# A change to a kernel

A Trainium2 kernel in raw Bass. Each change is traced through the code before it is run; then its result is given, and at the end why.

## The inputs

From the reference program:

~~~python
kernel_name = 'mk_early_fusion_embed_d1_tok_img768_r4_24fd2d'
~~~

The reference program's inputs, by name, type and shape:

~~~text
x: float32 [64, 3, 84, 84]
x_txt: int32 [64, 32]
L0_tok_w0: float32 [12, 3, 3, 3]
L0_tok_s0: float32 [12]
L0_tok_b0: float32 [12]
L0_tok_wdw: float32 [588, 1, 3, 3]
L0_tok_sdw: float32 [588]
L0_tok_bdw: float32 [588]
L0_tok_wpw: float32 [588, 12, 1, 1]
L0_tok_spw: float32 [588]
L0_tok_bpw: float32 [588]
L0_tok_w1: float32 [48, 12, 4, 4]
L0_tok_s1: float32 [48]
L0_tok_b1: float32 [48]
L0_tok_w2: float32 [48, 48, 2, 2]
L0_tok_s2: float32 [48]
L0_tok_b2: float32 [48]
L0_tok_w3: float32 [192, 48, 2, 2]
L0_tok_s3: float32 [192]
L0_tok_b3: float32 [192]
L0_txt_embedding: float32 [50257, 192]
L0_txt_pos_encoding: float32 [1, 512, 192]
L0_txt_ln_g: float32 [4, 192]
L0_txt_ln_b: float32 [4, 192]
L0_txt_in_w: float32 [4, 576, 192]
L0_txt_conv_w: float32 [4, 288, 1, 3]
L0_txt_dt_w: float32 [4, 288, 288]
L0_txt_dt_b: float32 [4, 288]
L0_txt_out_w: float32 [4, 192, 288]
L0_txt_layer_scale: float32 [4, 192]
L0_txt_final_g: float32 [192]
L0_txt_final_b: float32 [192]
L0_attn_W_qkv: float32 [192, 4608]
L0_attn_b_qkv: float32 [4608]
L0_attn_W_proj: float32 [1536, 192]
L0_attn_b_proj: float32 [192]
L0_ffn_Wr: float32 [8, 192]
L0_ffn_Wi: float32 [8, 768, 192]
L0_ffn_bi: float32 [8, 768]
L0_ffn_Wo: float32 [8, 192, 768]
L0_ffn_bo: float32 [8, 192]
~~~

## The kernel

This version passes the check below. Parts that the changes do not touch are left out, as marked.

~~~python
from contextlib import ExitStack
import concourse.bass as bass
from concourse import mybir
F32 = mybir.dt.float32
F32R = mybir.dt.float32r
BF16 = mybir.dt.bfloat16
I32 = mybir.dt.int32
U32 = mybir.dt.uint32
ALU = mybir.AluOpType
ACT = mybir.ActivationFunctionType
AX_X = mybir.AxisListType.X
BATCH = 64
D = 192
HALF = D // 2
TEXT_LEN = 32
IMG_LEN = 25
SEQ = IMG_LEN + TEXT_LEN
TOKENS = BATCH * SEQ
EPS = 1e-5
LN2 = 0.6931471805599453
LAYERS = 4
# ... lines 22 to 25 left out
def text_stage(nc, io, wait_carrier):
# ... lines 27 to 33 left out
    IN, C = 2 * DI_CHUNKS, DI_CHUNKS
    with ExitStack() as ctx:
        def sb(name, shape, dt=F32):
            return ctx.enter_context(nc.sbuf_tensor("txt_sb_" + name, shape, dt))
        def ps(name, shape):
            return ctx.enter_context(nc.psum_tensor("txt_ps_" + name, shape, F32))
        def sem(name):
            return ctx.enter_context(nc.semaphore("txt_" + name))
# ... lines 42 to 48 left out
        taps = sb("taps", [HALF, LAYERS, C, 3])
# ... lines 50 to 74 left out
        const_loaded = sem("const_loaded")
# ... lines 76 to 103 left out
        scaled = sem("scaled")
        final_ready = sem("final_ready")
        h_stored = sem("h_stored")
# ... lines 107 to 402 left out
HEADS = 8
TILES = TOKENS // PAIR
SCALING = float(D) ** 0.5
def attention_stage(nc, io, rows, wait_carrier):
    GB = 4
    GT = GB * SEQ
# ... lines 409 to 411 left out
    BLOCKS = 2 * HEADS // 2 * 3
# ... lines 413 to 415 left out
    STAGES = 3
    PART = 4
# ... lines 418 to 421 left out
    BIG, SMALL = 128, D - 128
    PIECES_AT = ((0,), (1, 2), (3,), (4, 5))
    with ExitStack() as ctx:
        def sb(name, shape, dt=F32):
            return ctx.enter_context(nc.sbuf_tensor("att_sb_" + name, shape, dt))
        def ps(name, shape):
            return ctx.enter_context(nc.psum_tensor("att_ps_" + name, shape, F32))
        def sem(name):
            return ctx.enter_context(nc.semaphore("att_" + name))
# ... lines 431 to 469 left out
        const_loaded = sem("const_loaded")
# ... lines 471 to 645 left out
        def _(pe):
# ... lines 647 to 671 left out
            def project_values(group, piece):
# ... lines 673 to 679 left out
                mm.then_inc(v_done, 1)
            def scores(b, par, j):
# ... lines 682 to 688 left out
                mm.then_inc(scored, 1)
            def turn_probs(b, j):
# ... lines 691 to 696 left out
                last.then_inc(probs_turned, 1)
            def mix_values(b, j):
# ... lines 699 to 706 left out
                mm.then_inc(out_done, 1)
            def project_out(pair, pair_par):
# ... lines 709 to 715 left out
                mm.then_inc(proj_done, 1)
# ... lines 717 to 746 left out
            pe.wait_ge(const_loaded, 16 * 4)
# ... lines 748 to 762 left out
        def _(act):
# ... lines 764 to 767 left out
            def take_blocks(group, par, blocks):
                for blk in blocks:
# ... lines 770 to 777 left out
                    if third < 2:
                        act.activation(wide[:, 2 * cp + third, :], slot, ACT.Identity,
                                       bias=qk_b[:, blk:blk + 1]).then_inc(ring_read, 1)
                    else:
                        act.activation(narrow[:, 2 * cp, :], slot[0:SMALL, :], ACT.Identity,
                                       bias=qk_b[0:SMALL, blk:blk + 1])
                        act.activation(narrow[:, 2 * cp + 1, :], slot[SMALL:128, :], ACT.Identity,
                                       bias=qk_b[SMALL:128, blk:blk + 1]).then_inc(ring_read, 1)
            def take_mixed(b, pair, j):
# ... lines 787 to 793 left out
                for odd in range(2):
                    last = act.activation(outT_rest[odd * SMALL:(odd + 1) * SMALL, pair_par, :, tokens],
                                          mixed[0:SMALL, 1, odd:HEADS:2, :], ACT.Copy)
                last.then_inc(outT_ready, 1)
# ... lines 798 to 813 left out
            act.wait_ge(const_loaded, 16 * 4)
# ... lines 815 to 823 left out
        def _(dve):
# ... lines 825 to 854 left out
            def add_residual(pair, par, t):
                dve.wait_ge(proj_done, pair + 1)
                dve.tensor_tensor(h1[:, par, t, :], h1[:, par, t, :], proj_ps[:, 0:D], ALU.add).then_inc(h1_ready, 1)
# ... lines 858 to 866 left out
            def out_normalise(tile, par, t):
                dve.wait_ge(out_rstd_ready, tile + 1)
                dve.sem_inc(wait_carrier, 1)
                dve.tensor_scalar(rows[:, bass.ds(tile, 1), 0:D].rearrange("p t d -> p (t d)"), h1[:, par, t, :],
                                  out_mv[:, 0:1], out_rstd[:, 0:1], ALU.subtract, ALU.mult).then_inc(out_normed, 1)
# ... lines 872 to 886 left out
            def body(group, par, k):
                for j in range(GB):
# ... lines 889 to 914 left out
                    dve.tensor_reduce(row_sum[:], p, AX_X, ALU.add).then_inc(sum_step, 1)
                    dve.wait_ge(sum_step, b * 3 + 1)
                    dve.tensor_scalar(sum_scaled[:], row_sum[:], SCALING, None, ALU.mult).then_inc(sum_step, 1)
# ... lines 918 to 920 left out
                    dve.tensor_tensor(p, p, wide(inv_sum), ALU.mult).then_inc(probs_ready, 1)
# ... lines 922 to 929 left out
            dve.wait_ge(const_loaded, 16 * 4)
# ... lines 931 to 942 left out
            take_turned_probs(BATCH - 1)
            dve.wait_ge(h_biased, groups)
            add_residual(TILES - 1, 1, 1)
            out_statistics(TILES - 1, 1, 1)
            out_normalise(TILES - 1, 1, 1)
IMG = 84
GRID = 7
REG = IMG // GRID
C0, C1, C2 = 3, 12, 48
SETS = 10
PER_SET = 5
UNITS = 4
UI = 8
IN_ROWS = PER_SET * C0 * 3
# ... lines 957 to 962 stand in the diff
    Y0 = 2 + (REG + 2) * ROW_Y0
    RPX = REG * REG
    PIX = UI * RPX
    TAPS, SPOTS = 16, 9
    OUT = IMG // 4
    KEPT = OUT - 1
    BI = 2 * UI
# ... lines 970 to 999 stand in the diff
        def ps(name, shape):
            return ctx.enter_context(nc.psum_tensor("img_ps_" + name, shape, F32))
        def sem(name):
            return ctx.enter_context(nc.semaphore("img_" + name))
        eye = sb("eye", [128, 64])
        w0 = sb("w0", [128, 3, 64])
# ... lines 1006 to 1017 stand in the diff
        diag = sb("diag", [128, 2, 9, 64])
        acc = sb("acc", [128, ACCS, PIX])
        y1 = sb("y1", [128, 2, PIX])
        y1_pe = sb("y1_pe", [128, 2, PIX // 2])
# ... lines 1022 to 1040 stand in the diff
        dw_tap = sem("dw_tap")
        dw_done = sem("dw_done")
        y1_ready = sem("y1_ready")
        pw_done = sem("pw_done")
# ... lines 1045 to 1056 stand in the diff
            return slice(64 * h, 64 * h + 64)
        def shifted(tile, ky, kx):
            at = ky * ROW_Y0 + kx
            return tile[:, at:at + REG * ROW_Y0].rearrange("p (y g c) -> p y g c", g=UI, c=PITCH)
        def images(lanes, s, i, first, ky, kx):
            return shifted(y0[lanes, s % 2, i], ky, kx)[:, :, first:first + 2, 0:REG]
        def window(s, i, ky, kx):
            return shifted(y0[:, s % 2, i], ky, kx).rearrange("p y g c -> p (y g) c")[:, :, 0:REG]
        def by_tap(lanes, j, bank):
            return y2[lanes, 2 * j + bank].rearrange("p (d n) -> p d n", d=4)[:, :, 0:2 * REG * 3].rearrange(
# ... lines 1067 to 1074 stand in the diff
            def load_x(n):
                if n >= UNITS * SETS:
                    return
                s, i = divmod(n, UNITS)
                if n >= 2:
                    before = divmod(n - 2, UNITS)
                    sp.wait_ge(ring_filled, ring_at["conv0", before[0], before[1], 1] + 1)
# ... lines 1082 to 1088 stand in the diff
                sp.wait_ge(taps_stored[b], 32 * (s + 1))
                if s >= 1:
                    sp.wait_ge(ring_filled, ring_at["conv1", s - 1, b] + 1)
                src = io["img_taps"][b].rearrange("h (r k c) (t n) -> k c t (h r) n", k=2, c=C1 // 2, t=TAPS)
                for k in range(2):
                    sp.dma_start(cols[:, b, k], src[k].rearrange("c t r n -> (c t) r n")).then_inc(cols_loaded[b], 16)
# ... lines 1095 to 1111 stand in the diff
                at = UNITS * (s + 1) + 2
                load_x(at)
                load_x(at + 1)
                if s >= 1:
                    store_taps(s - 1, 0)
                load_x(at + 2)
                if s >= 1:
                    load_cols(s - 1, 0)
                if s < SETS:
                    swap(s)
                if s >= 1:
                    store_taps(s - 1, 1)
# ... lines 1124 to 1145 stand in the diff
                k = ring_at[use]
                if k >= 2:
                    pe.wait_ge(ring_emptied, k - 1)
                return ring[:, k % 2]
            def conv0(s, i):
                n = UNITS * s + i
                pe.wait_ge(x_loaded[n % 2], 32 * (n // 2 + 1))
                for j in range(2):
                    out = enter("conv0", s, i, j)
                    for dx in range(3):
                        for h, c in QUADS:
                            at = (4 * j + 2 * c) * XI
                            rows = x[64 * h:64 * h + IN_ROWS, n % 2, at:at + 2 * XI].rearrange("p (r c) -> p r c", c=REG + 2)
                            mm = pe.matmul(out[full_half(c), h, 0:2 * RPX], w0[64 * h:64 * h + IN_ROWS, dx, :],
                                           rows[:, :, dx:dx + REG], start=(dx == 0), stop=(dx == 2))
# ... lines 1161 to 1167 stand in the diff
                    for c, h in QUADS:
                        mm = pe.matmul(out[full_half(h), c, 0:2 * RPX], diag[half(c), s % 2, t, :],
# ... lines 1170 to 1180 stand in the diff
                else:
# ... lines 1182 to 1188 stand in the diff
                        else:
                            src = y1[half(c), (PE_UNIT * s + i) % 2].rearrange("p (y g c) -> p y g c", g=UI, c=REG)[:, :, at:at + 2]
                        pe.matmul(by_tap(full_half(h), j, c), w, split_x(src), start=True, stop=False)
                    for c, h in QUADS:
                        if i == PE_UNIT and c != h:
                            src = shifted(y0_swapped[half(c)], 1, 1)[:, :, 4 * j + 2 * c:4 * j + 2 * c + 2, 0:REG]
                        elif i == PE_UNIT:
                            src = images(half(c), s, i, 4 * j + 2 * c, 1, 1)
                        else:
                            src = images(half(c), s, i, 4 * j + 2 * h, 1, 1)
                        mm = pe.matmul(by_tap(full_half(h), j, c), eye[half(c), :], split_x(src), start=False, stop=True)
                mm.then_inc(pw_done, 1)
            def conv1(s, b):
                pe.wait_ge(cols_loaded[b], 32 * (s + 1))
                out = enter("conv1", s, b)
                for bank in range(2):
                    for k in range(2):
                        for side in range(2):
                            spots = cols[:, b, k, side * PER_SET:(side + 1) * PER_SET, bank * UI * SPOTS:(bank + 1) * UI * SPOTS]
# ... lines 1208 to 1255 stand in the diff
                for j in range(2):
# ... lines 1257 to 1263 stand in the diff
            def gelu_depthwise(s, i):
                m = PE_UNIT * s + i
# ... lines 1266 to 1285 stand in the diff
                    src = y2[:].rearrange("p b (d n) -> p b d n", d=4)[:, :, :, 0:2 * REG * 3].rearrange(
                        "p b d (g v w e) -> p w b d g v e", v=3, w=4, e=3)[:, dy]
                    last = act.activation(dst, src, ACT.Gelu, bias=par[:, s, P_BPW:P_BPW + 1])
                last.then_inc(taps_ready, 1)
            def take_conv1(s, b):
                k = ring_at["conv1", s, b]
                act.wait_ge(ring_filled, k + 1)
                for bank in range(2):
                    src = ring[:, k % 2, bank, 0:PER_SET * UI * SPOTS].rearrange("p (f y x) -> p f y x", y=3, x=3 * PER_SET)
                    at = b * BI + bank * UI
                    for ry in range(GRID):
                        r0, r1 = max(PER_SET * s, GRID * ry), min(PER_SET * (s + 1), GRID * (ry + 1))
                        if r0 >= r1:
                            continue
                        ny, x0 = min(3, KEPT - 3 * ry), 3 * (r0 - GRID * ry)
                        nx, from_x = min(3 * (r1 - r0), KEPT - x0), 3 * (r0 - PER_SET * s)
                        dst = z1[:, at:at + UI].rearrange("p f (y x) -> p f y x", x=KEPT)[:, :, 3 * ry:3 * ry + ny, x0:x0 + nx]
# ... lines 1303 to 1346 stand in the diff
                        m = PE_UNIT * s + i
                        out = acc[:, m % ACCS, :].rearrange("p (n c) -> p n c", c=REG)
                        w = par[:, s, P_DW + 3 * ky + kx:P_DW + 3 * ky + kx + 1]
                        src = window(s, i, ky, kx)
                        if k == 0:
                            dve.wait_ge(ring_emptied, ring_at["conv0", s, i, 1] + 1)
                            if m >= ACCS:
                                dve.wait_ge(y1_ready, m - ACCS + 1)
                            done = dve.tensor_scalar(out, src, w, None, ALU.mult)
                        else:
# ... lines 1357 to 1370 stand in the diff
ROW = D + 2
SLOT = 128
SLOTS = (2 * TOKENS + EXPERTS * (SLOT - 1)) // SLOT
REGION = TOKENS + SLOT
SPARE = EXPERTS * REGION
def routing_stage(nc, io, best, slots):
    BT = ROUTE_TILES
    NB = TILES // BT
    BE = BT * EXPERTS
    with ExitStack() as ctx:
        def sb(name, shape, dt=F32):
            return ctx.enter_context(nc.sbuf_tensor("rt_sb_" + name, shape, dt))
        def ps(name, shape):
            return ctx.enter_context(nc.psum_tensor("rt_ps_" + name, shape, F32))
        def sem(name):
            return ctx.enter_context(nc.semaphore("rt_" + name))
# ... lines 1387 to 1394 left out
        zeros = sb("zeros", [128, D])
        pad_rows = sb("pad_rows", [128, ROW])
        second = sb("second", [PAIR, TILES, ROW])
        rows = (best, second)
# ... lines 1399 to 1408 left out
        before = sb("before", [PAIR, TILES + 1, EXPERTS])
# ... lines 1410 to 1431 left out
        const_loaded = sem("const_loaded")
# ... lines 1433 to 1456 left out
        def _(sp):
            for dst, name in ((ident, "ident"), (router_w, "router_w"), (earlier, "earlier"), (token_no, "token_no"),
                              (pad_no, "pad_no"), (region_at, "region_at"), (slot_no, "slot_no")):
                sp.dma_start(dst[:], io[name]).then_inc(const_loaded, 16)
            sp.wait_ge(consts_set, 3)
            sp.dma_start(io["out"][TOKENS:TOKENS + SLOT], zeros[:]).then_inc(zeros_stored, 16)
# ... lines 1463 to 1465 left out
            for e in range(EXPERTS):
                at = sp.value_load(pad_at[0:1, e:e + 1], min_val=e * REGION, max_val=e * REGION + TOKENS)
                sp.dma_start(io["dispatch"][bass.ds(at, SLOT), :], pad_rows[:]).then_inc(pads_stored, 16)
# ... lines 1469 to 1471 left out
        def _(pool):
            pool.iota(number[:], pattern=[[1, EXPERTS]], base=0, channel_multiplier=0,
                      allow_small_or_imprecise_dtypes=True).then_inc(consts_set, 1)
            pool.memset(zeros[:], 0.0).then_inc(consts_set, 1)
            pool.memset(pad_rows[:], 0.0).then_inc(consts_set, 1)
            pool.wait_ge(consts_set, 3)
            def dispatch(b):
# ... lines 1479 to 1482 left out
                for t in range(b * BT, (b + 1) * BT):
                    for k in range(2):
                        pool.indirect_dma_start(io["dispatch"], bass.IndirectOffsetOnAxis(dest[:, k, t:t + 1], 0),
                                                rows[k][:, t, :], None).then_inc(scattered, 16)
# ... lines 1487 to 1490 left out
        def _(pe):
            pe.wait_ge(const_loaded, 16 * 7)
            def turn(t):
                if t >= 2:
                    pe.wait_ge(xnT_ready, t - 1)
                for h in range(2):
                    last = pe.transpose(turned_ps[:, t % 2, h * PAIR:(h + 1) * PAIR],
                                        best[:, t, h * HALF:(h + 1) * HALF], ident[0:PAIR, 0:PAIR])
                last.then_inc(turned, 1)
            def logits_of(t):
# ... lines 1501 to 1504 left out
                for h in range(2):
                    mm = pe.matmul(logits_ps[:, b % 2, i * EXPERTS:(i + 1) * EXPERTS], xnT[:, t % 2, h, :],
                                   router_w[:, h, :], start=(h == 0), stop=(h == 1))
                mm.then_inc(logits_done, 1)
            def count(b):
                at = slice(b * BT, (b + 1) * BT)
# ... lines 1511 to 1529 left out
        def _(act):
            def ratio_of(b):
                at = slice(b * BT, (b + 1) * BT)
                act.wait_ge(gap_ready, b + 1)
                act.activation(ratio[:, at], gap[:, at], ACT.Exp).then_inc(ratio_ready, 1)
# ... lines 1535 to 1544 left out
        def _(dve):
# ... lines 1546 to 1551 left out
            def route(b):
# ... lines 1553 to 1561 left out
                dve.tensor_tensor(gap[:, at], top[:, at, 1], top[:, at, 0], ALU.subtract).then_inc(gap_ready, 1)
# ... lines 1563 to 1570 left out
                dve.tensor_tensor(either[:, at], picked[:, 0], picked[:, 1], ALU.add).then_inc(either_ready, 1)
# ... lines 1572 to 1582 left out
                dve.tensor_tensor(place[:], place_ps[:, b % 2, 0:BE].rearrange("p (t e) -> p t e", e=EXPERTS),
                                  region_at[:], ALU.add).then_inc(place_read, 1)
# ... lines 1585 to 1591 left out
                dve.tensor_copy(dest[:, :, at], dest_f[:]).then_inc(dest_ready, 1)
            dve.memset(before[:, 0, :], 0.0).then_inc(before_ready, 1)
            dve.wait_ge(before_ready, 1)
            dve.wait_ge(consts_set, 3)
            dve.wait_ge(const_loaded, 16 * 7)
# ... lines 1597 to 1628 left out
def expert_stage(nc, io, slots, wait_carrier):
# ... lines 1630 to 1633 left out
    HB = FB // 2
    with ExitStack() as ctx:
        def sb(name, shape, dt=F32):
            return ctx.enter_context(nc.sbuf_tensor("moe_sb_" + name, shape, dt))
        def ps(name, shape):
            return ctx.enter_context(nc.psum_tensor("moe_ps_" + name, shape, F32))
        def sem(name):
            return ctx.enter_context(nc.semaphore("moe_" + name))
# ... lines 1642 to 1724 left out
        def _(pool):
            def add(s, i, k):
# ... lines 1727 to 1731 left out
                pool.indirect_dma_start(io["out"], bass.IndirectOffsetOnAxis(x[:, i, D:D + 1].bitcast(U32), 0),
                                        result[:, i % 2, :], None, compute_op=ALU.add).then_inc(added, 16)
# ... lines 1734 to 1736 left out
        def _(pe):
            def turn(s, i, k):
# ... lines 1739 to 1741 left out
                for h in range(2):
                    last = pe.transpose(turned_ps[:, i % 2, h * SLOT:(h + 1) * SLOT],
                                        x[:, i, h * HALF:(h + 1) * HALF], ident[:])
                last.then_inc(turned, 1)
            def up(s, i, k):
                pe.wait_ge(up_loaded[i % 2], use_of_pair(i, k) * 32)
                pe.wait_ge(xT_ready, s + 1)
                for b in range(2):
                    if reached(s, 2):
                        pe.wait_ge(hidden_ready, (s - 2) * FB + (b + 1) * HB)
                    for m in range(b * HB, (b + 1) * HB):
                        for h in range(2):
                            mm = pe.matmul(up_ps[:, (i % 2) * 2 + b, (m - b * HB) * SLOT:(m - b * HB + 1) * SLOT],
                                           up_w[:, i % 2, h, m * 128:(m + 1) * 128], xT[:, i % 2, h, :],
                                           start=(h == 0), stop=(h == 1))
                    mm.then_inc(up_done, 1)
            def down_of(s, i, k):
# ... lines 1759 to 1762 left out
                for m in range(FB):
                    mm = pe.matmul(down_ps[:, i % 2, 0:D], hidden[:, i % 2, m, :],
                                   down[:, i % 2, m * D:(m + 1) * D], start=(m == 0), stop=(m == FB - 1))
                mm.then_inc(down_done, 1)
# ... lines 1767 to 1787 left out
        def _(act):
            def gelu(s, i, k):
# ... lines 1790 to 1792 left out
                for m in range(FB):
                    if m % HB == 0:
                        act.wait_ge(up_done, s * 2 + (m // HB + 1))
                    act.activation(hidden[:, i % 2, m, :],
                                   up_ps[:, (i % 2) * 2 + m // HB, (m % HB) * SLOT:(m % HB + 1) * SLOT], ACT.Gelu,
                                   bias=up_b[:, i % 2, m:m + 1]).then_inc(hidden_ready, 1)
            over_slots(act, gelu)
        @block.vector
        def _(dve):
# ... lines 1802 to 1807 left out
            def weigh(s, i, k):
# ... lines 1809 to 1812 left out
                dve.tensor_tensor(biased[:, i % 2], down_ps[:, i % 2, 0:D], down[:, i % 2, FB * D:(FB + 1) * D],
                                  ALU.add).then_inc(bias_added, 1)
# ... lines 1815 to 1838 left out
def build_program(nc, io):
    with nc.semaphore("wait_carrier") as wait_carrier:
        image_stage(nc, io, wait_carrier)
        text_stage(nc, io, wait_carrier)
        with nc.sbuf_tensor("slots", [1, 3, SLOTS], I32) as slots:
            with nc.sbuf_tensor("rows", [PAIR, TILES, ROW], F32) as rows:
                attention_stage(nc, io, rows, wait_carrier)
                routing_stage(nc, io, rows, slots)
            expert_stage(nc, io, slots, wait_carrier)
def _layouts(a):
# ... lines 1849 to 1876 left out
    pw = a["L0_attn_W_proj"].reshape(HEADS, D, D)
# ... lines 1878 to 1886 left out
        for dy in range(3):
# ... lines 1888 to 1890 left out
    for i in range(UNITS):
        for h in range(2):
            for e in range(UI):
                j, c, odd = e // 4, e % 4 // 2, e % 2
                image = 32 * c + UI * i + 4 * j + 2 * h + odd if i == PE_UNIT else 32 * h + UI * i + e
                img_x[:, i, h, :, e] = patches[:, :, image]
    out["img_x"] = img_x.reshape(SETS * UNITS, 2, IN_ROWS, UI * XI)
    w0 = np.zeros((2, 64, 3, 64), f)
    for r in range(PER_SET):
        w0[:, r * 9:(r + 1) * 9, :, r * C1:(r + 1) * C1] = a["L0_tok_w0"].transpose(1, 2, 3, 0).reshape(9, 3, C1)
    out["img_w0"] = w0.reshape(128, 3, 64)
    def on_lanes(v):
        return np.tile(np.pad(v, ((0, 64 - LANES), (0, 0))), (2, 1))
    out["img_sb0"] = on_lanes(np.tile(np.stack([a["L0_tok_s0"], a["L0_tok_b0"]], 1), (PER_SET, 1)))
    def by_region(v):
        return np.pad(v.reshape(GRID * GRID, C1, -1), ((0, 1), (0, 0), (0, 0))).reshape(SETS, LANES, -1)
    par = np.concatenate([by_region(a["L0_tok_wdw"]), by_region(a["L0_tok_sdw"]), by_region(a["L0_tok_bdw"]), by_region(a["L0_tok_bpw"])], 2)
    out["img_par"] = on_lanes(par.transpose(1, 0, 2).reshape(LANES, -1)).reshape(128, SETS, -1)
    wpw = by_region(a["L0_tok_wpw"]).reshape(SETS, PER_SET, C1, C1)
    spw = by_region(a["L0_tok_spw"]).reshape(SETS, PER_SET, C1)
    pw = np.zeros((2, 2, 64, SETS, 64), f)
    for r in range(PER_SET):
# ... lines 1913 to 1933 stand in the diff
    down_b = np.broadcast_to(a["L0_ffn_bo"][:, None, :], (EXPERTS, P, D))
    out["up_b"] = a["L0_ffn_bi"].reshape(EXPERTS, F // P, P).transpose(0, 2, 1)
    out["down_w"] = np.concatenate([down_w, down_b], 2)
    out["earlier"] = np.stack([np.triu(np.ones((PAIR, PAIR)), 1), np.ones((PAIR, PAIR))], 1).astype(np.float32)
    out["token_no"] = np.arange(TOKENS, dtype=np.int32).reshape(TILES, PAIR).T
    out["pad_no"] = (TOKENS + np.arange(SLOT, dtype=np.int32))[:, None]
    starts = np.arange(EXPERTS, dtype=np.float32) * REGION
    out["region_at"] = np.broadcast_to(starts, (PAIR, ROUTE_TILES, EXPERTS))
    out["slot_no"] = np.arange(SLOTS, dtype=np.float32)[None]
    return {name: np.ascontiguousarray(v) for name, v in out.items()}
def kernel(**inputs):
# ... lines 1945 to 1949 left out
    io = {name: nc.dram_tensor("in_" + name, v.shape, mybir.dt.from_np(v.dtype), kind="ExternalInput").ap()
          for name, v in arrays.items()}
    io["out"] = nc.dram_tensor("out_dram", (TOKENS + SLOT, D), F32, kind="ExternalOutput").ap()
    io["h"] = nc.dram_tensor("h_dram", (TOKENS, D), F32).ap()
    io["v"] = nc.dram_tensor("v_dram", (TOKENS, HEADS * D), F32).ap()
    io["img_taps"] = nc.dram_tensor("img_taps_dram", (2, 2, LANES, 16 * 2 * UI * 9), F32).ap()
    io["dispatch"] = nc.dram_tensor("dispatch_dram", (SPARE + SLOT, ROW), F32).ap()
# ... lines 1957 to 1959 left out
~~~

## The check

Each version is built for the chip and then run in the instruction-level simulator with its race detector on. The run must end, and the outputs must be finite and agree with the reference within bounds. A version can fail by a data race, a semaphore race, a deadlock, NaN or inf, wrong values, a read of memory that it has not written, or a refusal by the build. The simulator fills memory that was never written with NaN and refuses most reads of bytes that still belong to an earlier tile.

## Change 1, to the kernel above

~~~diff
--- before.py
+++ after.py
@@ -957,6 +957,7 @@
 LANES = PER_SET * C1
 XI = REG * (REG + 2)
 PE_UNIT = UNITS - 1
+ONES_ROW = (1.0, 16.0)
 def image_stage(nc, io, wait_carrier):
     PITCH = REG + 1
     ROW_Y0 = UI * PITCH
@@ -970,30 +971,47 @@
     RUN = BI * SPOTS
     P_DW, P_SDW, P_BDW, P_BPW, P_LEN = 0, 9, 10, 11, 12
     ORDER = [(1, 1)] + [(i // 3, i % 3) for i in range(9) if i != 4]
-    ACCS = 4
+    ACCS = 5
+    OUT_X = 5
     QUADS = [(0, 0), (0, 1), (1, 0), (1, 1)]
-    ring_at = {}
+    LAST = SETS - 1
+    LATE = 3
+    STRIP = OUT_X * BATCH // 4
+    CONV2_AFTER = {4: 0, 6: 1, 7: 2}
+    ring_at, pw_at = {}, {}
     def enter_ring(*use):
         ring_at[use] = len(ring_at)
+    def enter_pw(s, i):
+        pw_at[s, i] = len(pw_at)
     for i in range(UNITS):
         for j in range(2):
             enter_ring("conv0", 0, i, j)
-    for s in range(SETS + 1):
+    for s in range(SETS):
         if s >= 1:
             enter_ring("dw", s - 1, 0)
         if s >= 2:
-            enter_ring("conv1", s - 2, 1)
+            enter_ring("conv1", s - 2, 0)
+        if s - 1 in CONV2_AFTER:
+            enter_ring("conv3", CONV2_AFTER[s - 1])
         for i in range(UNITS):
             if s >= 1 and i == 2:
                 enter_ring("dw", s - 1, 1)
+                if s >= 2:
+                    enter_ring("conv1", s - 2, 1)
+            if s >= 1:
+                enter_pw(s - 1, i)
             if s + 1 < SETS:
                 for j in range(2):
                     enter_ring("conv0", s + 1, i, j)
-        if s >= 1:
-            enter_ring("conv1", s - 1, 0)
-    enter_ring("conv1", SETS - 1, 1)
-    def pw_at(s, i):
-        return UNITS * s + i
+        if s in CONV2_AFTER:
+            enter_ring("conv2", CONV2_AFTER[s])
+    for j in range(2):
+        enter_ring("dw", LAST, j)
+    for i in (PE_UNIT, 0, 1, 2):
+        enter_pw(LAST, i)
+    for use in (("conv1", LAST - 1, 0), ("conv1", LAST - 1, 1), ("conv2", LATE), ("conv1", LAST, 0), ("conv3", LATE),
+                ("conv1", LAST, 1), ("conv2", LATE + 1), ("conv3", LATE + 1)):
+        enter_ring(*use)
     with ExitStack() as ctx:
         def sb(name, shape, dt=F32):
             return ctx.enter_context(nc.sbuf_tensor("img_sb_" + name, shape, dt))
@@ -1006,12 +1024,11 @@
         sb0 = sb("sb0", [128, 2])
         w1 = sb("w1", [96, 2, 64])
         sb1 = sb("sb1", [128, 2])
-        w2 = sb("w2", [128, 4, 128])
+        w2 = sb("w2", [128, 4, 64])
         sb2 = sb("sb2", [128, 2])
         w3 = sb("w3", [128, 4, D])
-        sb3 = sb("sb3", [128, 2, D])
         par = sb("par", [128, SETS, P_LEN])
-        pw_w = sb("pw_w", [128, 2, SETS, 64])
+        pw_w = sb("pw_w", [128, SETS, 64])
         x = sb("x", [128, 2, UI * XI])
         y0 = sb("y0", [128, 2, UNITS, Y0])
         y0_swapped = sb("y0_swapped", [128, Y0])
@@ -1022,19 +1039,21 @@
         taps = sb("taps", [128, 2, TAPS, RUN])
         cols = sb("cols", [96, 2, 2, 2 * PER_SET, RUN])
         z1 = sb("z1", [128, BATCH // 2, KEPT * KEPT])
+        z2 = sb("z2", [128, 4, 2 * STRIP])
+        early_tok = sb("tok", [STRIP, 2, 2, D])
+        last_tok = y1[0:STRIP, 0, 0:4 * D].rearrange("p (c a d) -> p c a d", c=2, a=2)
+        pw_scale = taps[:, 0].rearrange("p t n -> p (t n)")[:, 0:SETS * 64].rearrange("p (s n) -> p s n", s=SETS)
+        scale3 = taps[:, 1].rearrange("p t n -> p (t n)")[:, 0:D]
         ring = ps("ring", [128, 2, 2, 512])
         y2 = ps("y2", [128, 4, 512])
-        tok = y0[0:4 * IMG_LEN].rearrange("p a u n -> p (a u n)")[:, 0:16 * D].rearrange("p (n d) -> p n d", d=D)
-        scaled = acc[0:4 * IMG_LEN].rearrange("p a n -> p (a n)")[:, 0:4 * D].rearrange("p (n d) -> p n d", d=D)
-        z2 = taps[:].rearrange("p b t n -> p (b t n)")[:, 0:4 * 32 * IMG_LEN].rearrange("p (t n) -> p t n", t=4)
         x_loaded = [sem(f"x_loaded_{b}") for b in range(2)]
         conv0_weights_loaded = sem("conv0_weights_loaded")
         par_loaded = sem("par_loaded")
         const_loaded = sem("const_loaded")
         even_pads_set = sem("even_pads_set")
         odd_pads_set = sem("odd_pads_set")
-        pw_scaled = sem("pw_scaled")
-        diag_ready = sem("diag_ready")
+        weights_scaled = sem("weights_scaled")
+        diag_loaded = [sem("diag_loaded_even"), sem("diag_loaded_odd")]
         ring_filled = sem("ring_filled")
         ring_emptied = sem("ring_emptied")
         y0_swap_done = sem("y0_swap_done")
@@ -1045,12 +1064,9 @@
         taps_ready = sem("taps_ready")
         taps_stored = [sem("taps_stored_0"), sem("taps_stored_1")]
         cols_loaded = [sem("cols_loaded_0"), sem("cols_loaded_1")]
-        conv2_done = sem("conv2_done")
-        z2_ready = sem("z2_ready")
-        conv3_done = sem("conv3_done")
-        tok_scaled = sem("tok_scaled")
-        tok_ready = sem("tok_ready")
         h_stored = sem("h_stored")
+        def tok(k):
+            return last_tok if k == LATE + 1 else early_tok[:]
         def half(h):
             return slice(64 * h, 64 * h + LANES)
         def full_half(h):
@@ -1067,8 +1083,6 @@
                 "p d (g y e) -> p g y e d", g=2, e=3)
         def split_x(view):
             return view.rearrange("p y g (e d) -> p g y e d", d=4)
-        def last_ps(n):
-            return y2[0:4 * IMG_LEN, n % 4, 0:D]
         block = ctx.enter_context(nc.Block())
         @block.sync
         def _(sp):
@@ -1082,7 +1096,7 @@
                 for h in range(2):
                     sp.dma_start(x[64 * h:64 * h + IN_ROWS, n % 2], io["img_x"][n, h]).then_inc(x_loaded[n % 2], 16)
             def store_taps(s, b):
-                sp.wait_ge(taps_ready, pw_at(s, 2 * b + 1) + 1)
+                sp.wait_ge(taps_ready, max(pw_at[s, 2 * b], pw_at[s, 2 * b + 1]) + 1)
                 for h in range(2):
                     sp.dma_start(io["img_taps"][b, h], taps[half(h), b].rearrange("p t n -> p (t n)")).then_inc(taps_stored[b], 16)
             def load_cols(s, b):
@@ -1095,17 +1109,29 @@
             def swap(s):
                 sp.wait_ge(ring_emptied, ring_at["conv0", s, PE_UNIT, 1] + 1)
                 if s >= 1:
-                    sp.wait_ge(pw_done, pw_at(s - 1, PE_UNIT) + 1)
+                    sp.wait_ge(pw_done, pw_at[s - 1, PE_UNIT] + 1)
                 for h in range(2):
                     sp.dma_start(y0_swapped[half(h)], y0[half(1 - h), s % 2, PE_UNIT]).then_inc(y0_swap_done, 16)
+            def load_diag(s):
+                if s >= 2:
+                    sp.wait_ge(ring_filled, ring_at["dw", s - 2, 1] + 1)
+                sp.dma_start(diag[:, s % 2], io["img_diag"][s]).then_inc(diag_loaded[s % 2], 16)
+            def store_tokens(k):
+                sp.wait_ge(ring_emptied, ring_at["conv3", k] + 1)
+                rows = io["h"].rearrange("(a c f t) d -> a c f t d", a=2, c=2, t=SEQ)
+                for c in range(2):
+                    for a in range(2):
+                        sp.dma_start(rows[a, c, :, k * OUT_X:(k + 1) * OUT_X], tok(k)[:, c, a]).then_inc(h_stored, 16)
             load_x(0)
             for dst, name in ((w0, "img_w0"), (sb0, "img_sb0")):
                 sp.dma_start(dst[:], io[name]).then_inc(conv0_weights_loaded, 16)
             load_x(1)
-            for dst, name in ((par, "img_par"), (pw_w, "img_pw"), (eye, "img_eye")):
-                sp.dma_start(dst[:], io[name]).then_inc(par_loaded, 16)
-            for dst, name in ((w1, "img_w1"), (sb1, "img_sb1"), (w2, "img_w2"), (sb2, "img_sb2"), (w3, "img_w3"), (sb3, "img_sb3")):
+            for dst, name in ((par[:], "img_par"), (pw_w[:], "img_pw"), (pw_scale, "img_pw_scale"), (w3[:], "img_w3"), (scale3, "img_scale3")):
+                sp.dma_start(dst, io[name]).then_inc(par_loaded, 16)
+            for dst, name in ((eye, "img_eye"), (w1, "img_w1"), (sb1, "img_sb1"), (w2, "img_w2"), (sb2, "img_sb2")):
                 sp.dma_start(dst[:], io[name]).then_inc(const_loaded, 16)
+            load_diag(0)
+            load_diag(1)
             for n in range(2, 2 + UNITS):
                 load_x(n)
             for s in range(SETS + 1):
@@ -1124,22 +1150,19 @@
                 load_x(at + 3)
                 if s >= 1:
                     load_cols(s - 1, 1)
-            rows = io["h"].rearrange("(a q g t) d -> q g t a d", a=2, g=4, t=SEQ)
-            for q in range(8):
-                sp.wait_ge(tok_ready, 2 * q + 2)
-                for g in range(4):
-                    sp.dma_start(rows[q, g, 0:IMG_LEN], tok[g * IMG_LEN:(g + 1) * IMG_LEN, 2 * q:2 * q + 2, :]).then_inc(h_stored, 16)
-            sp.wait_ge(h_stored, 16 * 32)
+                if 2 <= s + 1 < SETS:
+                    load_diag(s + 1)
+                if s - 1 in CONV2_AFTER:
+                    store_tokens(CONV2_AFTER[s - 1])
+            store_tokens(LATE)
+            store_tokens(LATE + 1)
+            sp.wait_ge(h_stored, 16 * 4 * OUT_X)
         @block.gpsimd
         def _(pool):
             pool.memset(y0[:, 1].rearrange("p u n -> p (u n)"), 0.0).then_inc(odd_pads_set, 1)
-            pool.wait_ge(par_loaded, 48)
-            pool.tensor_tensor(pw_w[:, 0], pw_w[:, 0], pw_w[:, 1], ALU.mult).then_inc(pw_scaled, 1)
-            for s in range(SETS):
-                if s >= 2:
-                    pool.wait_ge(ring_filled, ring_at["dw", s - 2, 1] + 1)
-                pool.tensor_tensor(diag[:, s % 2], eye[:].unsqueeze(1).to_broadcast([128, 9, 64]),
-                                   par[:, s, P_DW:P_DW + 9].unsqueeze(2).to_broadcast([128, 9, 64]), ALU.mult).then_inc(diag_ready, 1)
+            pool.wait_ge(par_loaded, 16 * 5)
+            pool.tensor_tensor(pw_w[:], pw_w[:], pw_scale, ALU.mult).then_inc(weights_scaled, 1)
+            pool.tensor_tensor(w3[:], w3[:], scale3.unsqueeze(1).to_broadcast([128, 4, D]), ALU.mult).then_inc(weights_scaled, 1)
         @block.tensor
         def _(pe):
             def enter(*use):
@@ -1161,7 +1184,7 @@
                     mm.then_inc(ring_filled, 1)
             def depthwise(s, j):
                 if j == 0:
-                    pe.wait_ge(diag_ready, s + 1)
+                    pe.wait_ge(diag_loaded[s % 2], 16 * (s // 2 + 1))
                     pe.wait_ge(ring_emptied, ring_at["conv0", s, PE_UNIT, 1] + 1)
                 out = enter("dw", s, j)
                 for t in range(9):
@@ -1170,11 +1193,11 @@
                                        images(half(c), s, PE_UNIT, 4 * j + 2 * h, t // 3, t % 3), start=(t == 0), stop=(t == 8))
                 mm.then_inc(ring_filled, 1)
             def pointwise(s, i):
-                m = pw_at(s, i)
+                m = pw_at[s, i]
                 if m >= 1:
                     pe.wait_ge(taps_ready, m)
                 if m == 0:
-                    pe.wait_ge(pw_scaled, 1)
+                    pe.wait_ge(weights_scaled, 2)
                 if i == PE_UNIT:
                     pe.wait_ge(ring_emptied, ring_at["dw", s, 1] + 1)
                     pe.wait_ge(y0_swap_done, 32 * (s + 1))
@@ -1182,7 +1205,7 @@
                     pe.wait_ge(y1_ready, PE_UNIT * s + i + 1)
                 for j in range(2):
                     for c, h in QUADS:
-                        w = pw_w[half(c), 0, s, :]
+                        w = pw_w[half(c), s, :]
                         at = 4 * j + 2 * h
                         if i == PE_UNIT:
                             src = y1_pe[half(c), j, 2 * h * RPX:(2 * h + 2) * RPX].rearrange("p (y g c) -> p y g c", g=2, c=REG)
@@ -1208,48 +1231,60 @@
                             mm = pe.matmul(out[full_half(side), bank, 0:PER_SET * UI * SPOTS].rearrange("p (n r e) -> p r n e", r=PER_SET, e=3),
                                            w1[:, k, :], spots.rearrange("p r (n e) -> p r n e", e=3), start=(k == 0), stop=(k == 1))
                 mm.then_inc(ring_filled, 1)
+            def conv2(k):
+                out = enter("conv2", k)
+                z = z1[:].rearrange("p f (y x) -> p y f x", x=KEPT)
+                for t in range(4):
+                    for a, c in QUADS:
+                        y = 4 * k + t // 2
+                        mm = pe.matmul(out[full_half(c), a, 0:4 * STRIP], w2[full_half(a), t, :],
+                                       z[full_half(a), y:y + 3:2, 16 * c:16 * c + 16, t % 2:t % 2 + 19:2], start=(t == 0), stop=(t == 3))
+                mm.then_inc(ring_filled, 1)
+            def conv3(k):
+                pe.wait_ge(ring_emptied, ring_at["conv2", k] + 1)
+                out = enter("conv3", k)
+                for a in range(2):
+                    for t in range(4):
+                        for c in range(2):
+                            mm = pe.matmul(out[0:STRIP, c, a * D:(a + 1) * D], z2[full_half(c), t, a * STRIP:(a + 1) * STRIP],
+                                           w3[full_half(c), t, :], start=(t == 0), stop=(t == 3))
+                mm.then_inc(ring_filled, 1)
             pe.wait_ge(conv0_weights_loaded, 32)
             for i in range(UNITS):
                 conv0(0, i)
-            pe.wait_ge(const_loaded, 16 * 6)
-            for s in range(SETS + 1):
+            pe.wait_ge(const_loaded, 16 * 5)
+            for s in range(SETS):
                 if s >= 1:
                     depthwise(s - 1, 0)
                 if s >= 2:
-                    conv1(s - 2, 1)
+                    conv1(s - 2, 0)
+                if s - 1 in CONV2_AFTER:
+                    conv3(CONV2_AFTER[s - 1])
                 for i in range(UNITS):
+                    if s >= 1 and i == 2:
+                        depthwise(s - 1, 1)
+                        if s >= 2:
+                            conv1(s - 2, 1)
                     if s >= 1:
-                        if i == 2:
-                            depthwise(s - 1, 1)
                         pointwise(s - 1, i)
                     if s + 1 < SETS:
                         conv0(s + 1, i)
-                if s >= 1:
-                    conv1(s - 1, 0)
-            conv1(SETS - 1, 1)
-            z = z1[:].rearrange("p b (y x) -> p b y x", x=KEPT)
-            for i in range(8):
-                if i == 0:
-                    pe.wait_ge(ring_emptied, len(ring_at))
-                if i >= 4:
-                    pe.wait_ge(z2_ready, i - 3)
-                for t in range(4):
-                    mm = pe.matmul(ring[:, i // 2 % 2, i % 2, 0:400], w2[:, t, :],
-                                   z[:, 4 * i:4 * i + 4, t // 2:t // 2 + 19:2, t % 2:t % 2 + 19:2],
-                                   start=(t == 0), stop=(t == 3))
-                mm.then_inc(conv2_done, 1)
-            for n in range(16):
-                q, a = divmod(n, 2)
-                pe.wait_ge(z2_ready, q + 1)
-                if n == 0:
-                    pe.wait_ge(taps_ready, UNITS * SETS)
-                if n >= 4:
-                    pe.wait_ge(tok_scaled, n - 3)
-                at = q * 4 * IMG_LEN
-                for t in range(4):
-                    mm = pe.matmul(last_ps(n), z2[64 * a:64 * a + 64, t, at:at + 4 * IMG_LEN],
-                                   w3[64 * a:64 * a + 64, t, :], start=(t == 0), stop=(t == 3))
-                mm.then_inc(conv3_done, 1)
+                if s in CONV2_AFTER:
+                    conv2(CONV2_AFTER[s])
+            depthwise(LAST, 0)
+            depthwise(LAST, 1)
+            pointwise(LAST, PE_UNIT)
+            conv1(LAST - 1, 0)
+            pointwise(LAST, 0)
+            pointwise(LAST, 1)
+            conv1(LAST - 1, 1)
+            pointwise(LAST, 2)
+            conv2(LATE)
+            conv1(LAST, 0)
+            conv3(LATE)
+            conv1(LAST, 1)
+            conv2(LATE + 1)
+            conv3(LATE + 1)
         @block.scalar
         def _(act):
             def take_conv0(s, i):
@@ -1257,7 +1292,7 @@
                     k = ring_at["conv0", s, i, j]
                     act.wait_ge(ring_filled, k + 1)
                     if s >= 2 and j == 0:
-                        act.wait_ge(pw_done, pw_at(s - 2, i) + 1)
+                        act.wait_ge(pw_done, pw_at[s - 2, i] + 1)
                     dst = shifted(y0[:, s % 2, i], 1, 1)[:, :, 4 * j:4 * j + 4, 0:REG].rearrange("p y (h g) c -> p h g y c", h=2)
                     src = ring[:, k % 2, :, 0:2 * RPX].rearrange("p h (g y c) -> p h g y c", y=REG, c=REG)
                     act.activation(dst, src, ACT.Gelu, scale=sb0[:, 0:1], bias=sb0[:, 1:2]).then_inc(ring_emptied, 1)
@@ -1266,20 +1301,20 @@
                 act.wait_ge(dw_done, m + 1)
                 if m >= 2:
                     before = divmod(m - 2, PE_UNIT)
-                    act.wait_ge(pw_done, pw_at(*before) + 1)
+                    act.wait_ge(pw_done, pw_at[before] + 1)
                 act.activation(y1[:, m % 2, :], acc[:, m % ACCS, :], ACT.Gelu, scale=par[:, s, P_SDW:P_SDW + 1],
                                bias=par[:, s, P_BDW:P_BDW + 1]).then_inc(y1_ready, 1)
             def take_depthwise(s, j):
                 k = ring_at["dw", s, j]
                 act.wait_ge(ring_filled, k + 1)
                 if s >= 1 and j == 0:
-                    act.wait_ge(pw_done, pw_at(s - 1, PE_UNIT) + 1)
+                    act.wait_ge(pw_done, pw_at[s - 1, PE_UNIT] + 1)
                 act.activation(y1_pe[:, j].rearrange("p (b n) -> p b n", b=2), ring[:, k % 2, :, 0:2 * RPX], ACT.Gelu,
                                scale=par[:, s, P_SDW:P_SDW + 1], bias=par[:, s, P_BDW:P_BDW + 1]).then_inc(ring_emptied, 1)
             def make_taps(s, i):
                 b, at = i // 2, i % 2 * UI * SPOTS
-                act.wait_ge(pw_done, pw_at(s, i) + 1)
-                if i % 2 == 0 and s >= 1:
+                act.wait_ge(pw_done, pw_at[s, i] + 1)
+                if s >= 1:
                     act.wait_ge(taps_stored[b], 32 * s)
                 for dy in range(4):
                     dst = taps[:, b, 4 * dy:4 * dy + 4, at:at + UI * SPOTS].rearrange("p d (b g v e) -> p b d g v e", b=4, v=3, e=3)
@@ -1303,44 +1338,69 @@
                         last = act.activation(dst, src[:, :, 0:ny, from_x:from_x + nx], ACT.Gelu,
                                               scale=sb1[:, 0:1], bias=sb1[:, 1:2])
                 last.then_inc(ring_emptied, 1)
+            def take_conv2(k):
+                act.wait_ge(ring_filled, ring_at["conv2", k] + 1)
+                for a in range(2):
+                    src = ring[:, ring_at["conv2", k] % 2, a, 0:4 * STRIP].rearrange("p (d n e) -> p d n e", d=2, e=2)
+                    dst = z2[:, :, a * STRIP:(a + 1) * STRIP].rearrange("p (d e) n -> p d n e", d=2)
+                    last = act.activation(dst, src, ACT.Gelu, scale=sb2[:, 0:1], bias=sb2[:, 1:2])
+                last.then_inc(ring_emptied, 1)
+            def take_conv3(k):
+                act.wait_ge(ring_filled, ring_at["conv3", k] + 1)
+                if 1 <= k <= LATE:
+                    act.wait_ge(h_stored, 16 * 4 * k)
+                act.activation(tok(k).rearrange("p c a d -> p c (a d)"), ring[0:STRIP, ring_at["conv3", k] % 2, :, 0:2 * D],
+                               ACT.Identity).then_inc(ring_emptied, 1)
             act.wait_ge(conv0_weights_loaded, 32)
             act.wait_ge(even_pads_set, 1)
             for i in range(UNITS):
                 take_conv0(0, i)
             act.wait_ge(odd_pads_set, 1)
-            act.wait_ge(par_loaded, 48)
-            act.wait_ge(const_loaded, 16 * 6)
-            for s in range(SETS + 1):
+            act.wait_ge(par_loaded, 16 * 5)
+            act.wait_ge(const_loaded, 16 * 5)
+            for s in range(SETS):
                 if s >= 1:
                     gelu_depthwise(s - 1, 0)
                     take_depthwise(s - 1, 0)
                     gelu_depthwise(s - 1, 1)
                 if s >= 2:
-                    take_conv1(s - 2, 1)
+                    take_conv1(s - 2, 0)
+                if s - 1 in CONV2_AFTER:
+                    take_conv3(CONV2_AFTER[s - 1])
                 for i in range(UNITS):
+                    if s >= 1 and i == 2:
+                        take_depthwise(s - 1, 1)
+                        if s >= 2:
+                            take_conv1(s - 2, 1)
                     if s >= 1:
-                        if i == 2:
-                            take_depthwise(s - 1, 1)
                         make_taps(s - 1, i)
                     if s + 1 < SETS:
                         take_conv0(s + 1, i)
                     if s >= 1 and i == 0:
                         gelu_depthwise(s - 1, 2)
-                if s >= 1:
-                    take_conv1(s - 1, 0)
-            take_conv1(SETS - 1, 1)
-            for i in range(8):
-                act.wait_ge(conv2_done, i + 1)
-                src = ring[:, i // 2 % 2, i % 2, 0:400].rearrange("p (a d x e) -> p d a x e", d=2, x=5, e=2)
-                at = 4 * i * IMG_LEN
-                dst = z2[:, :, at:at + 4 * IMG_LEN].rearrange("p (d e) (a x) -> p d a x e", d=2, x=5)
-                for dy in range(2):
-                    last = act.activation(dst[:, dy], src[:, dy], ACT.Gelu, scale=sb2[:, 0:1], bias=sb2[:, 1:2])
-                last.then_inc(z2_ready, 1)
+                if s in CONV2_AFTER:
+                    take_conv2(CONV2_AFTER[s])
+            take_depthwise(LAST, 0)
+            take_depthwise(LAST, 1)
+            make_taps(LAST, PE_UNIT)
+            gelu_depthwise(LAST, 0)
+            gelu_depthwise(LAST, 1)
+            take_conv1(LAST - 1, 0)
+            make_taps(LAST, 0)
+            gelu_depthwise(LAST, 2)
+            make_taps(LAST, 1)
+            take_conv1(LAST - 1, 1)
+            make_taps(LAST, 2)
+            take_conv2(LATE)
+            take_conv1(LAST, 0)
+            take_conv3(LATE)
+            take_conv1(LAST, 1)
+            take_conv2(LATE + 1)
+            take_conv3(LATE + 1)
         @block.vector
         def _(dve):
             dve.memset(y0[:, 0].rearrange("p u n -> p (u n)"), 0.0).then_inc(even_pads_set, 1)
-            dve.wait_ge(par_loaded, 48)
+            dve.wait_ge(par_loaded, 16 * 5)
             for s in range(SETS):
                 for k, (ky, kx) in enumerate(ORDER):
                     for i in range(PE_UNIT):
@@ -1357,14 +1417,6 @@
                             dve.wait_ge(dw_tap, 8 * PE_UNIT * s + PE_UNIT * (k - 1) + i + 1)
                             done = dve.scalar_tensor_tensor(out, src, w, out, ALU.mult, ALU.add)
                         done.then_inc(dw_tap if k < 8 else dw_done, 1)
-            for n in range(16):
-                dve.wait_ge(conv3_done, n + 1)
-                if n >= 4:
-                    dve.wait_ge(tok_ready, n - 3)
-                rows = slice(0, 4 * IMG_LEN)
-                dve.tensor_tensor(scaled[:, n % 4, :], last_ps(n), sb3[rows, 0, :], ALU.mult).then_inc(tok_scaled, 1)
-                dve.wait_ge(tok_scaled, n + 1)
-                dve.tensor_tensor(tok[:, n, :], scaled[:, n % 4, :], sb3[rows, 1, :], ALU.add).then_inc(tok_ready, 1)
 EXPERTS = 8
 F = 768
 ROUTE_TILES = 4
@@ -1913,21 +1965,31 @@
         own = slice(r * C1, (r + 1) * C1)
         pw[0, :, own, :, own] = wpw[:, r].transpose(2, 0, 1)
         pw[1, :, own, :, own] = spw[None, :, r]
-    out["img_pw"] = pw.transpose(1, 2, 0, 3, 4).reshape(128, 2, SETS, 64)
+    out["img_pw"], out["img_pw_scale"] = pw.reshape(2, 128, SETS, 64)
+    diag = np.zeros((SETS, 2, 64, 9, 64), f)
+    for lane in range(LANES):
+        diag[:, :, lane, :, lane] = par[:, None, lane, :9]
+    out["img_diag"] = diag.reshape(SETS, 128, 9, 64)
     out["img_eye"] = on_lanes(np.eye(LANES, 64, dtype=f))
     w1 = a["L0_tok_w1"].transpose(1, 2, 3, 0).reshape(2, 96, C2).transpose(1, 0, 2)
     out["img_w1"] = np.pad(w1, ((0, 0), (0, 0), (0, 64 - C2)))
     def padded_pair(s, b):
         return np.tile(np.pad(np.stack([s, b], 1), ((0, 64 - C2), (0, 0))), (2, 1))
     out["img_sb1"] = padded_pair(a["L0_tok_s1"], a["L0_tok_b1"])
-    out["img_sb2"] = padded_pair(a["L0_tok_s2"], a["L0_tok_b2"])
-    w2 = np.zeros((2, 64, 4, 2, 64), f)
-    for k in range(2):
-        w2[k, :C2, :, k, :C2] = a["L0_tok_w2"].transpose(1, 2, 3, 0).reshape(C2, 4, C2)
-    out["img_w2"] = w2.reshape(128, 4, 128)
-    w3 = np.pad(a["L0_tok_w3"].transpose(1, 2, 3, 0).reshape(C2, 4, D), ((0, 64 - C2), (0, 0), (0, 0)))
+    sb2 = padded_pair(a["L0_tok_s2"], a["L0_tok_b2"])
+    sb2[[C2, 64 + C2]] = ONES_ROW
+    out["img_sb2"] = sb2
+    w2 = np.zeros((64, 4, 64), f)
+    w2[:C2, :, :C2] = a["L0_tok_w2"].transpose(1, 2, 3, 0).reshape(C2, 4, C2)
+    out["img_w2"] = np.tile(w2, (2, 1, 1))
+    w3 = np.zeros((64, 4, D), f)
+    w3[:C2] = a["L0_tok_w3"].transpose(1, 2, 3, 0).reshape(C2, 4, D)
+    w3[C2, 0] = a["L0_tok_b3"]
     out["img_w3"] = np.tile(w3, (2, 1, 1))
-    out["img_sb3"] = np.broadcast_to(np.stack([a["L0_tok_s3"], a["L0_tok_b3"]])[None], (128, 2, D))
+    scale3 = np.ones((64, D), f)
+    scale3[:C2] = a["L0_tok_s3"]
+    scale3[C2] = 1 / ONES_ROW[1]
+    out["img_scale3"] = np.tile(scale3, (2, 1))
     out["router_w"] = a["L0_ffn_Wr"].reshape(EXPERTS, 2, HALF).transpose(2, 1, 0)
     out["up_w"] = a["L0_ffn_Wi"].reshape(EXPERTS, F, 2, HALF).transpose(0, 3, 2, 1).reshape(EXPERTS, HALF, 2 * F)
     down_w = a["L0_ffn_Wo"].reshape(EXPERTS, D, F // P, P).transpose(0, 3, 2, 1).reshape(EXPERTS, P, -1)
~~~

### Trace

1. Inventory of the diff.
 - Constants: ONES_ROW, ACCS 4→5, OUT_X, LAST = 9, LATE = 3, STRIP = 80, CONV2_AFTER {4:0, 6:1, 7:2}. Ring order and `pw_at` are rebuilt.
 - Buffers: w2 [128,4,64], pw_w [128,SETS,64], new z2 and tok. `last_tok` lies in y1; `pw_scale` and `scale3` lie in taps.
 - Semaphores: `weights_scaled` and `diag_loaded[2]` are new. The conv2/conv3/tok semaphores go.
 - SP: `store_taps` wait, `load_diag`, `store_tokens`, and the load lists.
 - Pool: scales pw_w and w3 and no longer builds diag.
 - PE: conv2 and conv3 enter the ring; conv1 moves; there is a new tail.
 - ACT: take_conv2, take_conv3, new tail. DVE: final scaling removed.
 - Layouts: diag, pw, sb2, w2, w3, scale3.

2. Shapes. REG = 12, RPX = 144, PIX = 8*144 = 1152, KEPT = 20. `last_tok` takes 4*D = 768 of 1152, so it is inside y1[:,0]. `pw_scale` takes 640 of 16*144 = 2304. Each conv2 group streams 2*16*10 = 320 = 4*STRIP columns, within a bank. The largest row is 4*4+1+2 = 19, inside KEPT.

3. PSUM groups. conv2 keeps four groups open across t, in bank a × half c. Each covers 64 output partitions, hence its own two quadrants. The Trainium skill's PSUM page clears bits per bank × written quadrants, so no start wipes another group. Row tile a goes only to bank a. conv3 puts row tile c in bank c and finishes a = 0 before it starts a = 1; clearing bits keeps the data. Closed.

4. Values. The spare row 48 of conv2 gets 0*1 + 16 through Gelu, about 16; w3[48,0] = b3, scaled by 1/16, gives b3 once. Rows below C2 carry s3. Diag: `diag[:, :, lane, :, lane]` takes (SETS,2,9) from `par[:, None, lane, :9]`, the same numbers as eye times par. pw reshaped to (2,128,SETS,64) unpacks weight and scale.

5. Is taps overwritten while scales are still read? Pool reads `pw_scale` and `scale3`, then increments `weights_scaled` twice. PE's pointwise with m = 0 waits for 2, and `make_taps(0,0)` waits `pw_done` >= 1. The write follows. par_loaded has five DMAs and every wait is 80; const_loaded likewise has five.

6. diag. `load_diag(2)` follows at SP s = 1 and waits for dw(0,1) filled. Depthwise waits 16*(s//2+1): s = 9 gives 80, the fifth odd load. The last load is at SP s = 8. No circle appears.

7. Ring and pointwise order. For s = 0..9 the three lists agree: dw(s-1,0), conv1(s-2,0), conv3, then at i = 2 dw(s-1,1) and conv1(s-2,1), conv0, conv2. The tail is dw, dw, conv1(8,0), conv1(8,1), conv2(3), conv1(9,0), conv3(3), conv1(9,1), conv2(4), conv3(4) in PE, ACT and ring_at. pw order in the tail is 3,0,1,2 (36..39) on both engines; `store_taps(9,1)` waits max+1 = 40.

8. Token buffers. take_conv3(1..3) waits h_stored 64k; store_tokens(k-1) sits earlier on SP. k = 4 writes y1 slot 0, last read by pointwise(9,1) with m = 28. conv3(4) fills later in PE order, so that read is done. The store's DRAM side is [16,5,192] against an SBUF [80,192]; element counts agree, and the Trainium skill's DMA page treats each side's slowest dim separately. Whether the builder insists on equal shapes is not shown.

9. z2. conv3 waits `ring_emptied` at conv2's index + 1, so z2 is written. take_conv2(4) overwrites after conv2(4) fills, which follows conv3(3) on PE. Closed.

10. z1: what orders conv2's read after ACT's write? The old code had `pe.wait_ge(ring_emptied, len(ring_at))`, now removed. conv2 has only `out = enter("conv2", k)`, which does `pe.wait_ge(ring_emptied, k - 1)` with ring index k: entries 0..k-2 are emptied, not the immediately preceding one.
 - conv2(0) at s = 4: rows 0..3 need regions 0..13; conv1 sets up to 2 give 0..14. Four conv0 entries follow conv1(2,1), so it is emptied. Good.
 - conv2(1): rows 4..7 need regions up to 20, sets up to 4 give 24. conv2(2): rows 8..11 need up to 27, sets up to 5 give 29. The conv0 gap is there both times.

11. conv2(3) in the tail: rows 12..15. Row 15 is ry = 5, regions 35..41. Set 8 holds 40..44, so r0 = 40, r1 = 42, x0 = 15, nx = 5. conv1(8,1) writes images 16..31 there, and conv2 with c = 1 reads them. conv1(8,1) is the entry just before conv2(3), so `enter` does not cover its emptying. Does `pointwise(LAST, 2)` between them close it? It waits `taps_ready` 39, met by make_taps(9,1), and y1_ready 30; on ACT both come before `take_conv1(LAST - 1, 1)`. No.

12. conv2(4): rows 16..19 need regions 35..48, which include set 9. The entry before it is conv1(9,1), and nothing lies between on PE. Its wait covers through conv3(3) only. `take_conv1(LAST, 1)` waits `ring_filled` from conv1(9,1) and writes z1 at images 16..31 while conv2(4) is free to read them. No other wait names that drain.

13. Weighing. The read and write of z1 by PE and ACT are unordered in two tail places, on every schedule. The bytes may also be still unwritten at the read, but the missing order is the primary fault. All else examined closes apart from the unseen DMA shape rule. The forecast is a data race on z1.

Verdict before the run: it fails with a data race (chance of passing: 6 in 100).

### Result

The version failed with a data race.

~~~text
RaceCondition: Single-core race (core 0)
READ(img_sb_z1) without proper synchronization with prior op WRITE(img_sb_z1) which is Activation instruction #348, but this READ is only synchronized with Activation instructions through #347.
Prior Instruction I-4009 : ACT Activation wait:S[img_ring_filled]>=124 out=[dt.float32@img_sb_z1_set+6715:[[12800, 128], [400, 8], [20, 3], [1, 5]]] in=[dt.float32@img_ps_ring_set+1024:[[2048, 128], [15, 24], [1, 5]], dt.float32@img_sb_sb1_set+1:[[2, 128], [1, 1]], dt.float32@img_sb_sb1_set:[[2, 128], [1, 1]], 0] func=ActivationFunctionType.Gelu 
Current Instruction I-3276 :  PE Matmult out=[dt.float32@img_ps_ring_set+131072:[[2048, 64], [1, 320]]] in=[dt.float32@img_sb_z1_set+6660:[[12800, 64], [40, 2], [400, 16], [2, 10]], dt.float32@img_sb_w2_set+128:[[256, 64], [1, 64]]] start_tensor_calc=False stop_tensor_calc=False tile_size=(64, 64) tile_position=(0, 64) 
~~~

## Trying a fix

Steps 11 and 12 found it. I-4009 waits `ring_filled` 124, so it drains `conv1(8,1)`, entry 123; +6715 is image 16, row 15, column 15. I-3276 is `conv2(3)`, t = 2, c = 1: +6660 starts at row 13 and also reads row 15.

~~~diff
--- before.py
+++ after.py
@@ -1233,4 +1233,5 @@
                 mm.then_inc(ring_filled, 1)
             def conv2(k):
+                pe.wait_ge(ring_emptied, ring_at["conv2", k])
                 out = enter("conv2", k)
                 z = z1[:].rearrange("p f (y x) -> p y f x", x=KEPT)
~~~

`conv2` now waits until every earlier ring entry is emptied: 124 for `conv2(3)`, 128 for `conv2(4)`, which orders both tail reads of `z1`. Those ACT drains precede `take_conv2` and need only earlier PE work, plus `h_stored` 192 before the second, so no circle appears. The earlier calls are only held longer. The remaining risk is a fault in `conv3(4)`, `last_tok` or the values, hidden because the run stopped first. Chance of passing: 88 in 100.

The patched version passed the check.

The pass confirms the wait in `conv2`. No run showed the `conv2(4)` race by itself, and the patched version was not run on a chip. In the tail the wait is exactly enough; `conv2(0)` to `conv2(2)` now also wait for a preceding `conv0` drain, an overlap given up. "Need only earlier PE work" is too narrow: on ACT, `gelu_depthwise(LAST, 2)` waits `dw_done` from DVE before `take_conv1(LAST - 1, 1)`.

## Why change 1 failed

The rule comes from the code: `enter` sizes its wait, `pe.wait_ge(ring_emptied, k - 1)`, for two PSUM slots, not for what the drains write to SBUF. Before the change, `pe.wait_ge(ring_emptied, len(ring_at))` held all conv2 work until `z1` was complete. The Trainium skill's architecture page says engines synchronize only through semaphores, so a chip could read old `z1` bytes (not run).

The trace in hindsight. Step 11 decided the case: it saw that neither `enter` nor `pointwise(LAST, 2)` reaches the drain of the directly preceding entry. Step 10 rightly cleared the three earlier calls by the conv0 entries in between.

Step 12's second race, `conv2(4)` against `take_conv1(LAST, 1)`, follows from the code, though the failing run stopped before it. In the patched version the same line orders it. Step 8's open doubt about the unequal DMA shapes is settled for the builder: the program was built and ran.

To carry over. When a final phase is interleaved into a PSUM ring and its global wait is removed, check that each read of an SBUF buffer the drains fill comes after some wait that covers the drains it needs; a ring wait can serve where enough entries lie in between. A two-slot ring wait of k - 1 leaves the immediately preceding drain uncovered.
